# Attention over context and tail, Mamba block, dequantised feed-forward

A Trainium2 kernel in raw Bass, and a series of changes to it. Each change is traced through the code, then its result is given.

The kernel normalises 128 rows (the tail), projects keys and values for them and for 2048 context rows, and then runs attention, a Mamba block and a dequantised feed-forward on the sync, Pool, ScalarE, DVE and TensorE queues. For the key, value and query projections each operand is split into a high and a low float32r part. Pool splits context chunks of 256 columns into `HH[j % 2]` and `HL[j % 2]`, while ScalarE and DVE split the transposed tail into `x_nH` and `x_nL`. TensorE walks chunks `j` from 0 (the tail) to 8, fills `banks[n % 4]` and raises `kv_filled` once per part, and ScalarE and DVE empty the banks. Only the explicit semaphore waits order one engine against another.

## The inputs

The reference program's inputs, by name, type and shape:

~~~text
x: float32 [1, 128, 512]
ctx_4096: float32 [1, 2048, 512]
L0_xattn_Wq: float32 [1536, 512]
L0_xattn_Wk: float32 [384, 512]
L0_xattn_Wv: float32 [384, 512]
L0_xattn_Wo: float32 [512, 1536]
L0_attn_W_in: float32 [2048, 512]
L0_attn_conv_w: float32 [1024, 4]
L0_attn_conv_b: float32 [1024]
L0_attn_Wx: float32 [64, 1024]
L0_attn_dt_ln_w: float32 [32]
L0_attn_b_ln_w: float32 [16]
L0_attn_c_ln_w: float32 [16]
L0_attn_Wdt: float32 [1024, 32]
L0_attn_dt_bias: float32 [1024]
L0_attn_A: float32 [1024, 16]
L0_attn_D_param: float32 [1024]
L0_attn_W_out: float32 [512, 1024]
L0_ffn_gate_w: int32 [512, 1792]
L0_ffn_gate_z: int32 [4, 1792]
L0_ffn_gate_s: float32 [4, 1792]
L0_ffn_up_w: int32 [512, 1792]
L0_ffn_up_z: int32 [4, 1792]
L0_ffn_up_s: float32 [4, 1792]
L0_ffn_down_w: int32 [1792, 512]
L0_ffn_down_z: int32 [14, 512]
L0_ffn_down_s: float32 [14, 512]
~~~

## The kernel

This version passes the check below. Parts that the changes do not touch are left out, as marked.

~~~python
from contextlib import ExitStack
import concourse.bass as bass
from concourse import mybir
F32 = mybir.dt.float32
F32R = mybir.dt.float32r
I32 = mybir.dt.int32
ALU = mybir.AluOpType
ACT = mybir.ActivationFunctionType
AX_X = mybir.AxisListType.X
P = 128
T = 128
D = 512
KD = D // P
CTX = 2048
S = CTX + T
KV, G, HD = 4, 4, 96
HK = HD + 1
VW = HD + 2
CH = 256
NCH = 1 + CTX // CH
KT = S // P
NT = KV * KT
LAG = 4
NP = LAG + 1
DI = 1024
DT = DI // P
N = 16
R = 32
TAPS = 4
I = 1792
IT = I // P
GI = 4
ZC = 448
DVE_STEPS = ((2, 5, 8, 11, 14), (2, 5, 8, 11, 14), (2, 5, 8, 11, 14), (1, 3, 5, 7, 9, 11, 13, 15))
LATE = 7
DT_B_C = ((0, R), (R, R + N), (R + N, R + 2 * N))
SCALE = float(HD) ** -0.5
LN_EPS = 1e-5
RMS_EPS = 1e-6
def chunk_cols(j):
    return (CTX, CTX + T) if j == 0 else ((j - 1) * CH, j * CH)
def build(nc, A, out):
    with ExitStack() as ctx:
        count = [0]
        def sem(name):
            return ctx.enter_context(nc.semaphore(name))
        def bank(name):
            return ctx.enter_context(nc.psum_tensor(name, [P, 512], F32))
        def at(offset, name, shape, dt=F32):
            with ExitStack() as hold:
                if offset:
                    count[0] += 1
                    hold.enter_context(nc.sbuf_tensor(f"skip{count[0]}", [P, offset // 4], F32))
                return hold.enter_context(nc.sbuf_tensor(name, shape, dt))
        class Row:
            def __init__(self, start):
                self.at = start
            def put(self, name, shape, dt=F32):
                n = 4
                for s in shape[1:]:
                    n *= s
                t = at(self.at, name, shape, dt)
                self.at += (n + 31) // 32 * 32
                return t
# ... lines 65 to 81 left out
        zs = fixed.at
        x_nH, x_nL = [at(zs + 4 * D * i, f"x_n{c}", [P, KD, T], F32R) for i, c in enumerate("HL")]
        k_at = zs + 4096
        keys = Row(k_at)
        KH = keys.put("KH", [HK, KV, S], F32R)
        kl_at = keys.at
        KL = keys.put("KL", [HK, KV, S], F32R)
        vh_at = keys.at
        VH = keys.put("VH", [P, KV, KT, VW], F32R)
        vl_at = keys.at
        VL = keys.put("VL", [P, KV, KT, VW], F32R)
        q_at = keys.at
        QH = keys.put("QH", [HK, KV, G * T], F32R)
        QL = keys.put("QL", [HK, KV, G * T], F32R)
        r_at = keys.at
        proj = Row(r_at)
        WKH, WKL, WVH, WVL = [proj.put(n, [P, KD, KV * HD], F32R) for n in ("WKH", "WKL", "WVH", "WVL")]
        HH = [proj.put(f"HH{i}", [P, KD, CH], F32R) for i in range(2)]
        HL = [proj.put(f"HL{i}", [P, KD, CH], F32R) for i in range(2)]
# ... lines 101 to 103 left out
        WQL, WQH = [at(wr_at + i * (proj.at - wr_at) // 2, f"WQ{c}", [P, KD, G * HD], F32R)
                    for i, c in enumerate("LH")]
        att = Row(r_at)
        PR = [att.put(f"PR{i}", [P, G * T]) for i in range(3)]
        PH = [att.put(f"PH{i}", [P, G * T], F32R) for i in range(NP)]
        PL = [att.put(f"PL{i}", [P, G * T], F32R) for i in range(NP)]
        WO = [att.put(f"WO{i}", [HD, G, D]) for i in range(2)]
# ... lines 111 to 114 left out
        ZB = D * 4
# ... lines 116 to 134 left out
        sig = at(mid + 8192, "sig", [P, DT, T])
        d_diag = at(kl_at + tail + D * 4, "d_diag", [P, DT, P])
        dBu = [at(o, f"dBu{i}", [P, N, T]) for i, o in enumerate((vl_at, vl_at + 8192, q_at + 10240))]
        du = at(vl_at + 16384, "du", [P, DT, T])
        g_s = at(vl_at + 20480, "g_s", [P, DT, T])
        x_T = x_n[:, :].rearrange("p (k t) -> p k t", k=KD)
        small = Row(q_at + 2048)
        sp = small.put("sp", [P, R + 2 * N])
        sq = small.put("sq", [P, R + 2 * N])
        dt_t = small.put("dt_t", [R + 1, T])
        sp_h = small.put("sp_h", [P, 2 * N], F32R)
        sp_l = small.put("sp_l", [P, 2 * N], F32R)
        y2 = [at(q_at + 2048 + 512 * i, f"y2{i}", [P, T]) for i in range(2)]
        ffn = Row(r_at)
        f_sig = [ffn.put(f"f_sig{i}", [P, GI * T]) for i in range(2)]
        h_T = ffn.put("h_T", [P, IT, T])
        y_out = ffn.put("y_out", [P, D])
        banks = [bank(f"bank{i}") for i in range(8)]
        aux = [[banks[4], banks[5]], [banks[6], banks[7]]]
        names = (
            "x_in wk_in wv_in wo_in0 wo_in1 wout_in winu_in wing_in wx_in par_in ctx_in0 ctx_in1 wq_in wq_high wq_low xT_low "
            "z_in0 z_in1 z_in2 wgate_in wup_in wdn_in out_done "
            "consts pads stat_ok rstd_ok xn_ok wk_split wv_split ctx_split wraw_free wq_free raw_free "
            "kv_filled kv_high kv_free aux_filled0 aux_filled1 aux_free0 aux_free1 q_high xT_high wk_high "
            "proj_done q_ok max_ok negmax_ok s_filled exp_ok pl_pool pl_dve pv_ok head_done o_raw_ok sums_filled recip_ok x_acc ident_ok "
            "deq_sub deq_pool deq_dve nT_filled nT_act nT_dve u_filled g_filled conv_a conv_ok sil_a u_ok gsil_a gs_ok "
            "ssm_filled rms_ok spn_ok bc_split tr_filled dt_ok dt_one diag_ok delta_filled neg_ok nabs_ok dl_a delta_ok du_ok "
            "bb_filled bb_act bb_dve zero_ok dA_ok dBu_dve dBu_pool scan_ok yc_ok yc_pool y_filled y2_ok y2_used x2_ok "
            "gu_filled fs_a h_part h_ok gu_free down_filled fin_ok act_seq dve_seq"
        ).split()
        q = {n: sem(n) for n in names}
        aux_filled = [q["aux_filled0"], q["aux_filled1"]]
        aux_free = [q["aux_free0"], q["aux_free1"]]
        aux_items = []
        step_extra = {}
        def add_aux(item):
            aux_items.append(item)
        pre = {}
        pre[0] = [("q", 0)]
        for j in range(1, NCH):
            pre[j] = [("mx", 0, j - 1)]
            if j in (1, 4):
                pre[j].append(("q", (j + 2) // 3))
        pre[NCH - 1] += [("mx", 0, NCH - 1), ("q", KV - 1), ("nm", 0)]
        for step in range(NT + LAG):
            todo = []
            h, t = step // KT, step % KT
# ... lines 182 to 198 left out
        def aux_of(item):
            i = aux_index[item]
            return i % 2, i // 2
        def projected(h):
            pair, k = aux_of(("pr", h, 1))
            return aux_filled[pair], k + 1
        def piece(kind, g, c):
            if kind == "down":
                return w_dn[:, g, :] if g < IT - 1 else w_dnx[:, 0, :]
            return (w_gate if kind == "gate" else w_up)[:, g, c * ZC:(c + 1) * ZC]
        units = [u for h in range(KV) for u in units_of(h)]
        owner = [h for h in range(KV) for _ in units_of(h)]
        def zeros_at(u):
            return z_b[u % 3 if u % 3 < 2 else (2, 3, 3, 4)[owner[u]]]
        def scales_at(u):
            return s_b[u % 3 if u % 3 < 2 else (2, 3, 3, 4)[owner[u]]]
        def scaled_by_dve(u):
            kind, _, c = units[u]
            return kind == "down" or (owner[u] == KV - 2 and c % 2 == 1)
        def scaled(u):
            n = sum(scaled_by_dve(i) for i in range(u + 1))
            return (q["deq_dve"], n) if scaled_by_dve(u) else (q["deq_pool"], u + 1 - n)
        def deq_at(s):
            h, t = s // KT, s % KT
            return int(1 <= h < KV and 6 <= t < (KT if h < KV - 1 else 14))
        def on_dve(s):
            h, t = s // KT, s % KT
            return t in DVE_STEPS[h]
        def low_part(s):
            n = sum(on_dve(i) for i in range(s + 1))
            return (q["pl_dve"], n) if on_dve(s) else (q["pl_pool"], s + 1 - n)
        def u_bank(i):
            return banks[(0, 1, 6, 7)[i // 2]]
        def bcast(k):
            return ((B_b if k < 4 else C_b)[:, 4 * (k % 4):4 * (k % 4) + 4, :],
                    banks[(0, 1, 4, 5)[k % 4]][:, :].rearrange("p (i t) -> p i t", i=4))
        def parts_before(i):
            return i + (i > 0)
        block = ctx.enter_context(nc.Block())
        @block.sync
        def _(sp_q):
            def load(dst, src, s):
                sp_q.dma_start(dst, src).then_inc(q[s], 16)
# ... lines 242 to 247 left out
            for j in range(1, NCH):
                if j in (1, 2, 4, 6):
                    if nq == 0:
                        sp_q.wait_ge(q["wraw_free"], 1)
                    else:
                        sp_q.wait_ge(q["wq_free"], nq)
                    load(w_raw[0][:], A["wq"][:, :, nq * G * HD:(nq + 1) * G * HD], "wq_in")
# ... lines 255 to 270 left out
            def load_unit():
                nonlocal unit
                if unit >= 3:
                    sp_q.wait_ge(*scaled(unit - 3))
                if zeros_at(unit) is z_b[4]:
                    sp_q.wait_ge(*projected(KV - 1))
                kind, g, c = units[unit]
                n = D if kind == "down" else ZC
                for dst, src in ((zeros_at(unit), A[kind + "_z"]), (scales_at(unit), A[kind + "_s"])):
                    load(dst[:, 0:n], src[g:g + 1, c * n:(c + 1) * n].to_broadcast([P, n]), f"z_in{unit % 3}")
                unit += 1
# ... lines 282 to 296 left out
                while unit < len(units) and owner[unit] == h:
                    load_unit()
                if h == KV - 2:
                    load(w_inu[:], A["w_in"][:, :, 0:DI], "winu_in")
                if h + 2 < KV:
                    sp_q.wait_ge(*projected(h))
                    load(WO[h % 2][:], A["wo"][:, (h + 2) * G:(h + 3) * G, :], f"wo_in{h % 2}")
            sp_q.wait_ge(q["fin_ok"], 1)
            sp_q.dma_start(out, y_out[:]).then_inc(q["out_done"], 16)
            sp_q.wait_ge(q["out_done"], 16)
        @block.gpsimd
        def _(pool):
            pool.memset(ident[:], 0.0).then_inc(q["zero_ok"], 1)
            pool.memset(eps[:, 0:1], LN_EPS)
            pool.memset(eps[:, 1:2], RMS_EPS)
            pool.memset(neg_max[:], 0.0)
            pool.memset(one[:], 1.0)
            pool.wait_ge(q["zero_ok"], 1)
            pool.affine_select(out=ident[:], in_=ident[:], compare_op=ALU.not_equal, fill=1.0, base=0,
                               pattern=[[-1, P]], channel_multiplier=1).then_inc(q["consts"], 1)
            for j in range(1, NCH):
                b = (j - 1) % 2
                pool.wait_ge(q[f"ctx_in{b}"], 16 * ((j - 1) // 2 + 1))
                if j >= 3:
                    pool.wait_ge(q["kv_filled"], kv_items_upto(j - 2))
                pool.tensor_scalar(HH[j % 2][:], c_raw[b][:], 1.0, None, ALU.mult).then_inc(q["ctx_split"], 1)
                pool.wait_ge(q["ctx_split"], 2 * j - 1)
                pool.tensor_tensor(HL[j % 2][:], c_raw[b][:], HH[j % 2][:].bitcast(F32),
                                   ALU.subtract).then_inc(q["ctx_split"], 1)
                pool.wait_ge(q["ctx_split"], 2 * j)
                pool.sem_inc(q["raw_free"], 1)
                if j == 1:
                    for m, (cells, value) in enumerate(((KH[HD:HK, :, :], 1.0), (KL[HD:HK, :, :], 0.0),
                                                        (QL[HD:HK, :, :], 0.0), (VH[:, :, :, HD:VW], 1.0),
                                                        (VL[:, :, :, HD:VW], 0.0))):
                        pool.memset(cells.bitcast(F32), value).then_inc(q["pads"], 1)
                        pool.wait_ge(q["pads"], m + 1)
            unit = 0
            def scale_unit():
                nonlocal unit
                kind, g, c = units[unit]
                if not scaled_by_dve(unit):
                    pool.wait_ge(q["deq_sub"], unit + 1)
                    w = piece(kind, g, c)
                    pool.tensor_tensor(w, w, scales_at(unit)[:, 0:ZC], ALU.mult).then_inc(q["deq_pool"], 1)
                unit += 1
            for s in range(NT):
                if not on_dve(s):
# ... lines 345 to 347 left out
                    pool.tensor_tensor(PL[s % NP][:], PR[s % 3][:], PH[s % NP][:].bitcast(F32),
                                       ALU.subtract).then_inc(q["pl_pool"], 1)
                for _ in range(deq_at(s)):
                    scale_unit()
# ... lines 352 to 372 left out
        def _(act):
            def rstd(src, dst, e, scale=1.0):
                act.activation(dst, src, ACT.Ln, bias=e, scale=scale).then_inc(q["act_seq"], 1)
                seq[0] += 1
                act.wait_ge(q["act_seq"], seq[0])
                return act.activation(dst, dst, ACT.Exp, scale=-0.5)
            seq = [0]
            def chain(ins):
                ins.then_inc(q["act_seq"], 1)
                seq[0] += 1
                act.wait_ge(q["act_seq"], seq[0])
            def take_nT(k):
                act.wait_ge(q["nT_filled"], 2 * k)
                act.activation(x_T[:, 0:KD // 2, :], banks[4][:, 0:2 * T].rearrange("p (k t) -> p k t", k=2),
                               ACT.Copy).then_inc(q["nT_act"], 1)
            act.preload_act_table_set("natural_log_exp_and_others")
            act.wait_ge(q["consts"], 1)
            act.wait_ge(q["stat_ok"], 1)
            rstd(stats[:, 7:8], norm[:, 0:1], eps[:, 0:1]).then_inc(q["rstd_ok"], 1)
            def evac_aux(item):
                pair, k = aux_of(item)
                src = aux[pair][0]
                if item[0] == "q":
                    act.wait_ge(q["wq_in"], 16 * (item[1] + 1))
                    act.wait_ge(q["wraw_free"], 2)
                    if item[1] > 0:
                        act.wait_ge(q["wq_free"], item[1])
                    act.activation(WQH[:], w_raw[0][:], ACT.Copy).then_inc(q["wq_high"], 1)
                act.wait_ge(aux_filled[pair], k + 1)
                if item[0] == "xT":
                    v = src[:, :].rearrange("p (k t) -> p k t", k=KD)
                    act.activation(x_nH[:], v, ACT.Copy).then_inc(q["xT_high"], 1)
                elif item[0] == "q":
                    act.activation(QH[0:HD, item[1], :], src[0:HD, :], ACT.Copy).then_inc(q["q_high"], 1)
                elif item[0] == "nm":
                    act.activation(QH[HD:HK, item[1], :], src[HD:HK, :], ACT.Copy).then_inc(aux_free[pair], 1)
            act.wait_ge(q["wk_in"], 16)
            for half in range(2):
                k = slice(KD // 2 * half, KD // 2 * (half + 1))
                act.activation(WKH[:, k, :], w_raw[0][:, k, :], ACT.Copy).then_inc(q["wk_high"], 1)
            evac_aux(("xT",))
            n = 0
            for j in range(NCH):
                lo, hi = chunk_cols(j)
                for part in range(kv_parts(j)):
                    act.wait_ge(q["kv_filled"], n + 1)
                    src = banks[n % 4]
                    if part < 2:
                        for dst, v in key_moves(KH, src, part, lo, hi):
                            last = act.activation(dst, v, ACT.Copy)
                        last.then_inc(q["kv_high"], 1)
                    else:
                        v = src[:, 0:KV * HD].rearrange("p (h d) -> p h d", h=KV)
                        act.activation(VH[:, :, lo // P + part - 2, 0:HD], v, ACT.Copy).then_inc(q["kv_high"], 1)
                    n += 1
                for item in pre[j]:
                    if item[0] in ("q", "nm"):
                        evac_aux(item)
            for s in range(NT + LAG):
# ... lines 432 to 442 left out
                if s >= LAG and (s - LAG) % KT == KT - 1:
                    hd = (s - LAG) // KT
                    act.wait_ge(q["head_done"], hd + 1)
                    if hd >= 1:
                        act.wait_ge(*projected(hd - 1))
                    act.activation(o_raw[:], banks[2][0:HK, :], ACT.Copy).then_inc(q["o_raw_ok"], 1)
                for item in step_extra[s]:
                    if item[0] == "nm":
                        evac_aux(item)
            act.wait_ge(q["par_in"], 16 * 7)
            for i in range(DT):
                last = act.activation(d_diag[:, i, :], ident[:], ACT.Copy, scale=d_par[:, i:i + 1])
            last.then_inc(q["diag_ok"], 1)
            act.wait_ge(q["stat_ok"], 2)
            rstd(stats[:, 7:8], norm[:, 0:1], eps[:, 0:1]).then_inc(q["rstd_ok"], 1)
            take_nT(1)
            def sigmoid(dst, src):
                chain(act.activation(dst, src, ACT.Exp, scale=-1.0))
                chain(act.activation(dst, dst, ACT.Ln, bias=1.0))
                return act.activation(dst, dst, ACT.Exp, scale=-1.0)
# ... lines 463 to 468 left out
            def gate_sigmoid(half):
                act.wait_ge(q["g_filled"], half + 1)
                sigmoid(g_s[:, 4 * half:4 * half + 4, :],
                        banks[2 + half][:, :].rearrange("p (i t) -> p i t", i=4)).then_inc(q["gsil_a"], 1)
# ... lines 473 to 484 left out
            act.wait_ge(q["tr_filled"], 1)
            act.activation(dt_t[0:R, :], banks[5][0:R, 0:T], ACT.Copy).then_inc(q["dt_ok"], 1)
            gate_sigmoid(1)
            for half in range(2):
# ... lines 489 to 492 left out
            def take_bcast(k):
                act.wait_ge(q["bb_filled"], k + 1)
                dst, src = bcast(k)
                act.activation(dst, src, ACT.Copy).then_inc(q["bb_act"], 1)
            take_bcast(1)
            for i in range(DT):
# ... lines 499 to 520 left out
        def _(dve):
            seq = [0]
            def chain(ins):
                ins.then_inc(q["dve_seq"], 1)
                seq[0] += 1
                dve.wait_ge(q["dve_seq"], seq[0])
            def norm_rows(k):
                chain(dve.bn_stats(stats[:, 0:6], x_res[:]))
                dve.bn_aggr(stats[:, 6:8], stats[:, 0:6]).then_inc(q["stat_ok"], 1)
                dve.wait_ge(q["stat_ok"], k + 1)
                dve.wait_ge(q["rstd_ok"], k + 1)
                for half in range(2):
                    c = slice(half * D // 2, (half + 1) * D // 2)
                    dve.tensor_scalar(x_n[:, c], x_res[:, c], stats[:, 6:7], norm[:, 0:1],
                                      ALU.subtract, ALU.mult).then_inc(q["xn_ok"], 1)
            def take_nT(k):
                dve.wait_ge(q["nT_filled"], 2 * k)
                dve.tensor_copy(x_T[:, KD // 2:, :], banks[5][:, 0:2 * T].rearrange("p (k t) -> p k t",
                                                                                    k=2)).then_inc(q["nT_dve"], 1)
            dve.wait_ge(q["x_in"], 16)
            norm_rows(0)
            dve.wait_ge(q["consts"], 1)
            dve.tensor_copy(ident_r[:], ident[:]).then_inc(q["ident_ok"], 1)
            def wk_low(half):
                k = slice(KD // 2 * half, KD // 2 * (half + 1))
                dve.wait_ge(q["wk_high"], half + 1)
                dve.tensor_tensor(WKL[:, k, :], w_raw[0][:, k, :], WKH[:, k, :].bitcast(F32),
                                  ALU.subtract).then_inc(q["wk_split"], 1)
            wk_low(0)
            pair, k = aux_of(("xT",))
            dve.wait_ge(q["xT_high"], 1)
            dve.tensor_tensor(x_nL[:], aux[pair][0][:, :].rearrange("p (k t) -> p k t", k=KD),
                              x_nH[:].bitcast(F32), ALU.subtract).then_inc(q["xT_low"], 1)
            dve.wait_ge(q["xT_low"], 1)
            dve.sem_inc(aux_free[pair], 1)
            wk_low(1)
            dve.wait_ge(q["wk_split"], 2)
            dve.sem_inc(q["wraw_free"], 1)
            dve.wait_ge(q["wv_in"], 16)
            chain(dve.tensor_copy(WVH[:], w_raw[1][:]))
            chain(dve.tensor_tensor(WVL[:], w_raw[1][:], WVH[:].bitcast(F32), ALU.subtract))
            dve.sem_inc(q["wv_split"], 1)
            dve.sem_inc(q["wraw_free"], 1)
            def take_aux(item):
                pair, k = aux_of(item)
                a, b = aux[pair]
                if item[0] == "q":
                    dve.wait_ge(q["wq_high"], item[1] + 1)
                    dve.tensor_tensor(WQL[:], w_raw[0][:], WQH[:].bitcast(F32), ALU.subtract).then_inc(q["wq_low"], 1)
                if item == ("pr", item[1], 0):
                    dve.wait_ge(q["sums_filled"], item[1] + 1)
                    dve.reciprocal(r_sum[:], banks[3][:, 0:G]).then_inc(q["recip_ok"], 1)
                    dve.wait_ge(q["recip_ok"], item[1] + 1)
                dve.wait_ge(aux_filled[pair], k + 1)
                if item[0] == "pr":
                    for m, bk in enumerate((a, b)):
                        dve.scalar_tensor_tensor(x_res[:], bk[:, :], r_sum[:, 2 * item[2] + m:2 * item[2] + m + 1],
                                                 x_res[:], ALU.mult, ALU.add).then_inc(q["x_acc"], 1)
                        dve.wait_ge(q["x_acc"], G * item[1] + 2 * item[2] + m + 1)
                    dve.sem_inc(aux_free[pair], 1)
                elif item[0] == "q":
                    h = item[1]
                    dve.wait_ge(q["q_high"], h + 1)
                    dve.tensor_tensor(QL[0:HD, h, :], a[0:HD, :], QH[0:HD, h, :].bitcast(F32),
                                      ALU.subtract).then_inc(aux_free[pair], 1)
                elif item[0] == "mx":
                    _, h, j = item
                    lo, hi = chunk_cols(j)
                    w = hi - lo
                    for m, bk in enumerate((a, b)):
                        last = dve.tensor_reduce(part_max[:, 2 * m:2 * m + 2, j],
                                                 bk[:, 0:2 * w].rearrange("p (g t) -> p g t", g=2), AX_X, ALU.max)
                    last.then_inc(aux_free[pair], 1)
                    if j == NCH - 1:
                        dve.wait_ge(aux_free[pair], k + 1)
                        dve.tensor_reduce(neg_max[:, HD + G * h:HD + G * (h + 1)], part_max[:], AX_X, ALU.max,
                                          negate=True).then_inc(q["max_ok"], 1)
                        dve.wait_ge(q["max_ok"], h + 1)
            unit = 0
            def gate(half):
                sl = slice(4 * half, 4 * half + 4)
                dve.wait_ge(q["gsil_a"], half + 1)
                dve.tensor_tensor(g_s[:, sl, :], g_s[:, sl, :], banks[2 + half][:, :].rearrange("p (i t) -> p i t", i=4),
                                  ALU.mult).then_inc(q["gs_ok"], 1)
            def take_bcast(k):
                dve.wait_ge(q["bb_filled"], k + 1)
                dst, src = bcast(k)
                dve.tensor_copy(dst, src).then_inc(q["bb_dve"], 1)
            def zero_unit():
                nonlocal unit
                kind, g, c = units[unit]
                h = owner[unit]
                loads = h + 1 if (kind, g) != ("down", IT - 1) else KV + 1
                dve.wait_ge(q[{"gate": "wgate_in", "up": "wup_in", "down": "wdn_in"}[kind]], 16 * loads)
                dve.wait_ge(q[f"z_in{unit % 3}"], 32 * (unit // 3 + 1))
                w = piece(kind, g, c)
                n = D if kind == "down" else ZC
                dve.tensor_tensor(w, w.bitcast(I32), zeros_at(unit)[:, 0:n], ALU.subtract).then_inc(q["deq_sub"], 1)
                if scaled_by_dve(unit):
                    dve.wait_ge(q["deq_sub"], unit + 1)
# ... lines 621 to 623 left out
            for j in range(NCH):
                lo, hi = chunk_cols(j)
                for part in range(kv_parts(j)):
                    dve.wait_ge(q["kv_high"], n + 1)
                    src = banks[n % 4]
                    if part < 2:
                        for (dst, v), (high, _) in zip(key_moves(KL, src, part, lo, hi), key_moves(KH, src, part, lo, hi)):
                            last = dve.tensor_tensor(dst, v, high.bitcast(F32), ALU.subtract)
                        last.then_inc(q["kv_free"], 1)
                    else:
                        v = src[:, 0:KV * HD].rearrange("p (h d) -> p h d", h=KV)
                        kt = lo // P + part - 2
                        dve.tensor_tensor(VL[:, :, kt, 0:HD], v, VH[:, :, kt, 0:HD].bitcast(F32),
                                          ALU.subtract).then_inc(q["kv_free"], 1)
                    n += 1
                for item in pre[j]:
                    take_aux(item)
            dve.wait_ge(q["proj_done"], 1)
            for s in range(NT + LAG):
                h, t = s // KT, s % KT
                if s < NT and on_dve(s):
# ... lines 645 to 647 left out
                    dve.tensor_tensor(PL[s % NP][:], PR[s % 3][:], PH[s % NP][:].bitcast(F32),
                                      ALU.subtract).then_inc(q["pl_dve"], 1)
                for item in step_extra[s]:
                    if item[0] in ("mx", "pr"):
# ... lines 652 to 661 left out
            for p in range(DT // 2):
                dve.wait_ge(q["conv_a"], p + 1)
                former = seq[0]
                for shift in range(1, TAPS):
                    for i in (2 * p, 2 * p + 1):
# ... lines 667 to 673 left out
                        if shift < TAPS - 1:
                            tap.then_inc(q["dve_seq"], 1)
                            seq[0] += 1
                        else:
                            tap.then_inc(q["conv_ok"], 1)
            zero_unit()
# ... lines 680 to 691 left out
            chain(dve.tensor_copy(sp_h[:], sp[:, R:]))
            dve.tensor_tensor(sp_l[:], sp[:, R:], sp_h[:].bitcast(F32), ALU.subtract).then_inc(q["bc_split"], 1)
            for half in range(2):
                sl = slice(4 * half, 4 * half + 4)
# ... lines 696 to 721 left out
            def gate_out(i):
                dve.wait_ge(q["y_filled"], i + 1)
                if i >= 2:
                    dve.wait_ge(q["y2_used"], i - 1)
                dve.tensor_tensor(y2[i % 2][:], banks[6 + i % 2][:, 0:T], g_s[:, i, :], ALU.mult).then_inc(q["y2_ok"], 1)
            def scan(i, part, parts):
                n = slice(part * N // parts, (part + 1) * N // parts)
                flat = dBu[i % 3][:, n, :].rearrange("p n t -> p (n t)")
                dve.wait_ge(q["dA_ok"], 2 * i + 2 * (part + 1) // parts)
                dve.tensor_tensor_scan(flat, dA[i % 2][:, n, :].rearrange("p n t -> p (n t)"), flat, 0.0,
                                       ALU.mult, ALU.add).then_inc(q["scan_ok"], 1)
            def times_c(i, part, parts):
                n = slice(part * N // parts, (part + 1) * N // parts)
                dve.wait_ge(q["scan_ok"], parts_before(i) + part + 1)
                dve.tensor_tensor(dBu[i % 3][:, n, :], dBu[i % 3][:, n, :], C_b[:, n, :], ALU.mult).then_inc(q["yc_ok"], 1)
# ... lines 737 to 747 left out
            for i in range(1, DT - 1):
                dve.wait_ge(q["dBu_pool"], i)
                scan(i, 0, 1)
                if i >= 2:
                    gate_out(i - 2)
                times_c(i, 0, 1 if i < DT - 2 else 2)
            dve.wait_ge(q["dBu_pool"], DT - 1)
            for part in range(2):
# ... lines 756 to 769 left out
                chain(dve.tensor_tensor(f_sig[m % 2][:, 0:n], banks[2 * (m % 2)][:, 0:n], f_sig[m % 2][:, 0:n], ALU.mult))
                dve.tensor_tensor(hs, banks[2 * (m % 2) + 1][:, 0:n], f_sig[m % 2][:, 0:n],
                                  ALU.mult).then_inc(q["h_part"], 1)
            dve.wait_ge(q["down_filled"], 1)
            dve.tensor_tensor(y_out[:], banks[5][:, :], x_res[:], ALU.add).then_inc(q["fin_ok"], 1)
        @block.tensor
        def _(pe):
            def mm3(dst, wh, wl, xh, xl, start, stop):
                pe.matmul(dst, wh, xh, start=start, stop=False)
                pe.matmul(dst, wh, xl, start=False, stop=False)
                return pe.matmul(dst, wl, xh, start=False, stop=stop)
            def start_aux(item):
                pair, k = aux_of(item)
                if k >= 1:
                    pe.wait_ge(aux_free[pair], k)
                a, b = aux[pair]
                if item[0] == "xT":
                    pe.wait_ge(q["consts"], 1)
                    for k4 in range(KD):
                        pe.wait_ge(q["xn_ok"], 1 + k4 // 2)
                        last = pe.transpose(a[:, k4 * T:(k4 + 1) * T], x_n[:, k4 * P:(k4 + 1) * P], ident[:])
                elif item[0] == "q":
                    h = item[1]
                    pe.wait_ge(q["xT_low"], 1)
                    pe.wait_ge(q["wq_low"], h + 1)
                    for g in range(G):
                        c = slice(g * HD, (g + 1) * HD)
                        for k4 in range(KD):
                            last = mm3(a[0:HD, g * T:(g + 1) * T], WQH[:, k4, c], WQL[:, k4, c],
                                       x_nH[:, k4, :], x_nL[:, k4, :], k4 == 0, k4 == KD - 1)
                elif item[0] == "mx":
                    _, h, j = item
                    lo, hi = chunk_cols(j)
                    if h == 0:
                        pe.wait_ge(q["kv_high"], kv_items_upto(j - 1) + 1)
                    pe.wait_ge(q["q_high"], h + 1)
                    for g in range(G):
                        bk = (a, b)[g // 2]
                        w = hi - lo
                        last = pe.matmul(bk[:, (g % 2) * w:(g % 2 + 1) * w], QH[0:HD, h, g * T:(g + 1) * T],
                                         KH[0:HD, h, lo:hi], start=True, stop=True)
                elif item[0] == "nm":
                    h = item[1]
                    pe.wait_ge(q["max_ok"], h + 1)
                    for g in range(G):
                        c = G * h + g
                        last = pe.matmul(a[0:HK, g * T:(g + 1) * T], neg_max[:, c:c + HK], ident[:],
                                         start=True, stop=True)
                elif item[0] == "pr":
                    _, h, half = item
                    if half == 0:
                        pe.wait_ge(q["o_raw_ok"], h + 1)
                        pe.wait_ge(q[f"wo_in{h % 2}"], 16 * (h // 2 + 1))
                        if h >= 1:
                            pe.wait_ge(q["recip_ok"], h)
                        for g in range(G):
                            last = pe.matmul(banks[3][:, g:g + 1], o_raw[HD:HK, g * T:(g + 1) * T], one[HD:HK, :],
                                             start=True, stop=True)
                        last.then_inc(q["sums_filled"], 1)
                    for m, bk in enumerate((a, b)):
                        g = 2 * half + m
                        last = pe.matmul(bk[:, :], o_raw[0:HD, g * T:(g + 1) * T], WO[h % 2][:, g, :],
                                         start=True, stop=True)
                last.then_inc(aux_filled[pair], 1)
                if item[0] == "q" and item[1] + 1 < KV:
                    pe.wait_ge(aux_filled[pair], aux_of(item)[1] + 1)
                    pe.sem_inc(q["wq_free"], 1)
            start_aux(("xT",))
            n = 0
            for j in range(NCH):
                lo, hi = chunk_cols(j)
                w = hi - lo
                hh, hl = (HH[j % 2], HL[j % 2]) if j else (x_nH, x_nL)
                if j == 0:
                    pe.wait_ge(q["xT_low"], 1)
                else:
                    pe.wait_ge(q["ctx_split"], 2 * j)
                for part in range(kv_parts(j)):
                    if n >= 4:
                        pe.wait_ge(q["kv_free"], n - 3)
                    dst = banks[n % 4]
                    if part < 2:
                        for m in range(2 - part):
                            c = slice((2 * part + m) * P, (2 * part + m + 1) * P)
                            for k4 in range(KD):
                                if j == 0:
                                    pe.wait_ge(q["wk_split"], 1 + k4 // 2)
                                last = mm3(dst[:, m * w:(m + 1) * w], WKH[:, k4, c], WKL[:, k4, c],
                                           hh[:, k4, 0:w], hl[:, k4, 0:w], k4 == 0, k4 == KD - 1)
                    else:
                        if n == 2:
                            pe.wait_ge(q["wv_split"], 1)
                        c = slice((part - 2) * P, (part - 1) * P)
                        for k4 in range(KD):
                            last = mm3(dst[:, 0:KV * HD], hh[:, k4, c], hl[:, k4, c],
                                       WVH[:, k4, :], WVL[:, k4, :], k4 == 0, k4 == KD - 1)
                    last.then_inc(q["kv_filled"], 1)
                    n += 1
                for item in pre[j]:
                    start_aux(item)
                    if j == NCH - 1 and item[0] == "q":
                        pair, k = aux_of(item)
                        pe.wait_ge(aux_filled[pair], k + 1)
                        pe.sem_inc(q["proj_done"], 1)
            pe.wait_ge(q["kv_free"], n)
            pe.wait_ge(q["pads"], 5)
            for s in range(NT + LAG):
                h, t = s // KT, s % KT
                if s < NT:
                    if t == 0:
                        pair, k = aux_of(("nm", h))
                        pe.wait_ge(aux_free[pair], k + 1)
                    if s >= 2:
                        pe.wait_ge(q["exp_ok"], s - 1)
# ... lines 884 to 902 left out
            def transposes(k):
                for k4 in range(KD):
                    pe.wait_ge(q["xn_ok"], 2 * k + 1 + k4 // 2)
                    last = pe.transpose(banks[4 + k4 // 2][:, k4 % 2 * T:(k4 % 2 + 1) * T],
                                        x_n[:, k4 * P:(k4 + 1) * P], ident[:])
                    if k4 % 2 == 1:
                        last.then_inc(q["nT_filled"], 1)
            def half_ready(k, k4):
                pe.wait_ge(q[("nT_act", "nT_dve")[k4 // 2]], k)
# ... lines 912 to 939 left out
            def broadcast(k):
                if k >= 4:
                    pe.wait_ge(*((q["bb_act"], 1) if k == 5 else (q["bb_dve"], (1, 1, 2, 3)[k - 4])))
                for m in range(4):
                    n = 4 * k + m
                    dst = banks[(0, 1, 4, 5)[k % 4]][:, m * T:(m + 1) * T]
                    pe.matmul(dst, sp_h[:, n:n + 1].to_broadcast([P, P]), ident_r[:], start=True, stop=False)
                    last = pe.matmul(dst, sp_l[:, n:n + 1].to_broadcast([P, P]), ident_r[:], start=False, stop=True)
                last.then_inc(q["bb_filled"], 1)
# ... lines 949 to 959 left out
            def mamba_out(i):
                pe.wait_ge(q["y2_ok"], i + 1)
                if i == 0:
                    pe.wait_ge(q["gs_ok"], 2)
                    pe.wait_ge(q["wout_in"], 16)
                last = pe.matmul(banks[2][:, :], y2[i % 2][:], w_out[:, i, :], start=(i == 0), stop=(i == DT - 1))
                last.then_inc(q["y2_used"], 1)
# ... lines 967 to 984 left out
            def down(m):
                pe.wait_ge(q["h_part"], m + 1)
                pe.wait_ge(*scaled(units.index(("down", min(GI * m + GI, IT) - 1, 0))))
                for i in range(GI * m, min(GI * m + GI, IT)):
                    w = w_dn[:, i, :] if i < IT - 1 else w_dnx[:, 0, :]
                    last = pe.matmul(banks[5][:, :], h_T[:, i, :], w, start=(i == 0), stop=(i == IT - 1))
                if m == ffn_groups() - 1:
                    last.then_inc(q["down_filled"], 1)
# ... lines 993 to 1010 left out
def ffn_groups():
    return (IT + GI - 1) // GI
def kv_parts(j):
    return 3 if j == 0 else 2 + CH // P
def key_moves(dst, src, part, lo, hi):
    w = hi - lo
    if part == 0:
        moves = [(dst[0:HD, 0:2, lo:hi], src[0:HD, 0:2 * w].rearrange("p (h t) -> p h t", h=2))]
    else:
        moves = [(dst[0:HD, 2, lo:hi], src[0:HD, 0:w])]
    third = HD // (KV - 1)
    for m in range(2 - part):
        tile = 2 * part + m
        moves.append((dst[tile * third:(tile + 1) * third, KV - 1, lo:hi], src[HD:P, m * w:(m + 1) * w]))
    return moves
def kv_items_upto(j):
    return sum(kv_parts(i) for i in range(j + 1))
def down_tiles(h):
    lo = (h * KT * VW) // D
    hi = ((h + 1) * KT * VW) // D
    return lo, (IT if h == KV - 1 else hi)
def units_of(h):
    u = [(k, h, c) for k in ("gate", "up") for c in range(I // ZC)]
    lo, hi = down_tiles(h)
    return u + [("down", i, 0) for i in range(lo, hi)]
def kernel(**inputs):
# ... lines 1037 to 1039 left out
    def rows(a, parts=P):
        return np.ascontiguousarray(a.reshape(-1, parts, a.shape[-1]).transpose(1, 0, 2))
    v = {k: np.asarray(a) for k, a in inputs.items()}
    m = {k[8:] if k.startswith("L0_attn_") else k: a for k, a in v.items()}
    third = HD // (KV - 1)
    k_rows = [r for h in range(KV - 1) for r in (*range(h * HD, (h + 1) * HD),
# ... lines 1046 to 1074 left out
    for name, a in data.items():
        a = np.ascontiguousarray(a)
        arrays["in_" + name] = a
        aps[name] = nc.dram_tensor("in_" + name, a.shape, mybir.dt.from_np(a.dtype), kind="ExternalInput").ap()
    out = nc.dram_tensor("y", (T, D), F32, kind="ExternalOutput").ap()
# ... lines 1080 to 1083 left out
~~~

## The check

Each version is built for the chip and then run in the instruction-level simulator with its race detector on. The run must end, and the outputs must be finite and agree with the reference within bounds. A version can fail by a data race (a PSUM bank conflict among them), a semaphore race, a deadlock, NaN or inf, wrong values, a read of memory that it has not written, or a refusal by the build. The simulator fills memory that was never written with NaN and refuses most reads of bytes that still belong to an earlier tile.

## Change 1, to the kernel above

~~~diff
--- before.py
+++ after.py
@@ -155,7 +155,7 @@
             "x_in wk_in wv_in wo_in0 wo_in1 wout_in winu_in wing_in wx_in par_in ctx_in0 ctx_in1 wq_in wq_high wq_low xT_low "
             "z_in0 z_in1 z_in2 wgate_in wup_in wdn_in out_done "
             "consts pads stat_ok rstd_ok xn_ok wk_split wv_split ctx_split wraw_free wq_free raw_free "
-            "kv_filled kv_high kv_free aux_filled0 aux_filled1 aux_free0 aux_free1 q_high xT_high wk_high "
+            "kv_filled kv_high kv_free aux_filled0 aux_filled1 aux_free0 aux_free1 q_high xT_copy xT_high wk_high tail_low "
             "proj_done q_ok max_ok negmax_ok s_filled exp_ok pl_pool pl_dve pv_ok head_done o_raw_ok sums_filled recip_ok x_acc ident_ok "
             "deq_sub deq_pool deq_dve nT_filled nT_act nT_dve u_filled g_filled conv_a conv_ok sil_a u_ok gsil_a gs_ok "
             "ssm_filled rms_ok spn_ok bc_split tr_filled dt_ok dt_one diag_ok delta_filled neg_ok nabs_ok dl_a delta_ok du_ok "
@@ -317,7 +317,7 @@
             for j in range(1, NCH):
                 b = (j - 1) % 2
                 pool.wait_ge(q[f"ctx_in{b}"], 16 * ((j - 1) // 2 + 1))
-                if j >= 3:
+                if j >= 2:
                     pool.wait_ge(q["kv_filled"], kv_items_upto(j - 2))
                 pool.tensor_scalar(HH[j % 2][:], c_raw[b][:], 1.0, None, ALU.mult).then_inc(q["ctx_split"], 1)
                 pool.wait_ge(q["ctx_split"], 2 * j - 1)
@@ -401,7 +401,9 @@
                 act.wait_ge(aux_filled[pair], k + 1)
                 if item[0] == "xT":
                     v = src[:, :].rearrange("p (k t) -> p k t", k=KD)
-                    act.activation(x_nH[:], v, ACT.Copy).then_inc(q["xT_high"], 1)
+                    act.activation(HH[0][:, :, 0:T], v, ACT.Copy).then_inc(q["xT_high"], 1)
+                    act.wait_ge(q["xT_high"], 1)
+                    act.activation(x_nH[:], HH[0][:, :, 0:T].bitcast(F32), ACT.Copy).then_inc(q["xT_copy"], 1)
                 elif item[0] == "q":
                     act.activation(QH[0:HD, item[1], :], src[0:HD, :], ACT.Copy).then_inc(q["q_high"], 1)
                 elif item[0] == "nm":
@@ -549,10 +551,11 @@
             wk_low(0)
             pair, k = aux_of(("xT",))
             dve.wait_ge(q["xT_high"], 1)
-            dve.tensor_tensor(x_nL[:], aux[pair][0][:, :].rearrange("p (k t) -> p k t", k=KD),
-                              x_nH[:].bitcast(F32), ALU.subtract).then_inc(q["xT_low"], 1)
-            dve.wait_ge(q["xT_low"], 1)
+            dve.tensor_tensor(HL[0][:, :, 0:T], aux[pair][0][:, :].rearrange("p (k t) -> p k t", k=KD),
+                              HH[0][:, :, 0:T].bitcast(F32), ALU.subtract).then_inc(q["tail_low"], 1)
+            dve.wait_ge(q["tail_low"], 1)
             dve.sem_inc(aux_free[pair], 1)
+            dve.tensor_copy(x_nL[:], HL[0][:, :, 0:T].bitcast(F32)).then_inc(q["xT_low"], 1)
             wk_low(1)
             dve.wait_ge(q["wk_split"], 2)
             dve.sem_inc(q["wraw_free"], 1)
@@ -790,6 +793,7 @@
                         last = pe.transpose(a[:, k4 * T:(k4 + 1) * T], x_n[:, k4 * P:(k4 + 1) * P], ident[:])
                 elif item[0] == "q":
                     h = item[1]
+                    pe.wait_ge(q["xT_copy"], 1)
                     pe.wait_ge(q["xT_low"], 1)
                     pe.wait_ge(q["wq_low"], h + 1)
                     for g in range(G):
@@ -839,9 +843,9 @@
             for j in range(NCH):
                 lo, hi = chunk_cols(j)
                 w = hi - lo
-                hh, hl = (HH[j % 2], HL[j % 2]) if j else (x_nH, x_nL)
+                hh, hl = HH[j % 2], HL[j % 2]
                 if j == 0:
-                    pe.wait_ge(q["xT_low"], 1)
+                    pe.wait_ge(q["tail_low"], 1)
                 else:
                     pe.wait_ge(q["ctx_split"], 2 * j)
                 for part in range(kv_parts(j)):
~~~

The normalised tail's high and low parts are now made in `HH[0]` and `HL[0]`, read there by the first projections, and copied to `x_nH` and `x_nL`, with Pool waiting on `kv_filled` from its second chunk. Two things are to be checked: whether the DVE copy out of `HL[0]` precedes Pool's overwrite of it, and whether the ScalarE copy out of `HH[0]` precedes Pool's overwrite of it.

DVE's `dve.tensor_copy(x_nL[:], HL[0][:, :, 0:T].bitcast(F32))` stands ahead of `wk_low(1)` on one queue, which the Trainium skill's PSUM page calls strict FIFO. `wk_low(1)` takes `wk_split` to 2, and the `j == 0` key matmuls wait for `1 + k4 // 2`, which is 2 at the last `k4`. Pool's `j == 2` chunk, the first to write index 0, waits for `kv_items_upto(0)`, the 3 increments of those projections. The read of `HL[0]` is therefore over before Pool writes there.

ScalarE writes `HH[0][:, :, 0:T]`, raising `xT_high`, and then issues the copy to `x_nH`, which raises `xT_copy`. The three projections wait for `tail_low`, `wk_split` and `wv_split`. Behind these stand `xT_high` and `wk_high`, which ScalarE raises ahead of the copy. `xT_copy` is awaited only in `start_aux` for a query item, and `("q", 0)` follows the third `kv_filled` increment.

Pool is thus released without any link to the copy. Its `tensor_scalar` into `HH[0]` races with ScalarE's read, and context values can land in `x_nH`.

Verdict: it fails with a data race.

Result: the version failed with a data race.

~~~text
RaceCondition: Single-core race (core 0)
WRITE(HH0) without proper synchronization with prior op READ(HH0) which is Activation instruction #6, but this WRITE is only synchronized with Activation instructions through #5.
Prior Instruction I-554 : ACT Activation wait:S[xT_high]>=1 out=[dt.float32r@x_nH_set:[[512, 128], [1, 512]]] in=[dt.float32@HH0_set:[[1024, 128], [256, 4], [1, 128]], 0, 1, 0] func=ActivationFunctionType.Copy  update:S[xT_copy]++1
[cut]
~~~

## Change 2, to the kernel above

~~~diff
--- before.py
+++ after.py
@@ -155,7 +155,7 @@
             "x_in wk_in wv_in wo_in0 wo_in1 wout_in winu_in wing_in wx_in par_in ctx_in0 ctx_in1 wq_in wq_high wq_low xT_low "
             "z_in0 z_in1 z_in2 wgate_in wup_in wdn_in out_done "
             "consts pads stat_ok rstd_ok xn_ok wk_split wv_split ctx_split wraw_free wq_free raw_free "
-            "kv_filled kv_high kv_free aux_filled0 aux_filled1 aux_free0 aux_free1 q_high xT_high wk_high "
+            "kv_filled kv_high kv_free aux_filled0 aux_filled1 aux_free0 aux_free1 q_high xT_copy xT_high wk_high tail_low "
             "proj_done q_ok max_ok negmax_ok s_filled exp_ok pl_pool pl_dve pv_ok head_done o_raw_ok sums_filled recip_ok x_acc ident_ok "
             "deq_sub deq_pool deq_dve nT_filled nT_act nT_dve u_filled g_filled conv_a conv_ok sil_a u_ok gsil_a gs_ok "
             "ssm_filled rms_ok spn_ok bc_split tr_filled dt_ok dt_one diag_ok delta_filled neg_ok nabs_ok dl_a delta_ok du_ok "
@@ -317,7 +317,7 @@
             for j in range(1, NCH):
                 b = (j - 1) % 2
                 pool.wait_ge(q[f"ctx_in{b}"], 16 * ((j - 1) // 2 + 1))
-                if j >= 3:
+                if j >= 2:
                     pool.wait_ge(q["kv_filled"], kv_items_upto(j - 2))
                 pool.tensor_scalar(HH[j % 2][:], c_raw[b][:], 1.0, None, ALU.mult).then_inc(q["ctx_split"], 1)
                 pool.wait_ge(q["ctx_split"], 2 * j - 1)
@@ -401,7 +401,9 @@
                 act.wait_ge(aux_filled[pair], k + 1)
                 if item[0] == "xT":
                     v = src[:, :].rearrange("p (k t) -> p k t", k=KD)
-                    act.activation(x_nH[:], v, ACT.Copy).then_inc(q["xT_high"], 1)
+                    act.activation(HH[0][:, :, 0:T], v, ACT.Copy).then_inc(q["xT_high"], 1)
+                    act.wait_ge(q["xT_high"], 1)
+                    act.activation(x_nH[:], HH[0][:, :, 0:T].bitcast(F32), ACT.Copy).then_inc(q["xT_copy"], 1)
                 elif item[0] == "q":
                     act.activation(QH[0:HD, item[1], :], src[0:HD, :], ACT.Copy).then_inc(q["q_high"], 1)
                 elif item[0] == "nm":
@@ -549,10 +551,11 @@
             wk_low(0)
             pair, k = aux_of(("xT",))
             dve.wait_ge(q["xT_high"], 1)
-            dve.tensor_tensor(x_nL[:], aux[pair][0][:, :].rearrange("p (k t) -> p k t", k=KD),
-                              x_nH[:].bitcast(F32), ALU.subtract).then_inc(q["xT_low"], 1)
-            dve.wait_ge(q["xT_low"], 1)
+            dve.tensor_tensor(HL[0][:, :, 0:T], aux[pair][0][:, :].rearrange("p (k t) -> p k t", k=KD),
+                              HH[0][:, :, 0:T].bitcast(F32), ALU.subtract).then_inc(q["tail_low"], 1)
+            dve.wait_ge(q["tail_low"], 1)
             dve.sem_inc(aux_free[pair], 1)
+            dve.tensor_copy(x_nL[:], HL[0][:, :, 0:T].bitcast(F32)).then_inc(q["xT_low"], 1)
             wk_low(1)
             dve.wait_ge(q["wk_split"], 2)
             dve.sem_inc(q["wraw_free"], 1)
@@ -790,6 +793,7 @@
                         last = pe.transpose(a[:, k4 * T:(k4 + 1) * T], x_n[:, k4 * P:(k4 + 1) * P], ident[:])
                 elif item[0] == "q":
                     h = item[1]
+                    pe.wait_ge(q["xT_copy"], 1)
                     pe.wait_ge(q["xT_low"], 1)
                     pe.wait_ge(q["wq_low"], h + 1)
                     for g in range(G):
~~~

The tail's split is now made in `HH[0]` and `HL[0]` and copied to `x_nH` and `x_nL`, which the first projections still read, and Pool waits on `kv_filled` from its second chunk. Two things are to be checked: whether the copies out of `HH[0]` and `HL[0]` precede Pool's overwrite, and whether the `j == 0` matmuls read `x_nH` only after its copy completes.

The copy out of `HL[0]` raises `xT_low`, and the `j == 0` pass waits for it before giving the 3 `kv_filled` increments that Pool needs at `j == 2`. That copy precedes the overwrite. The copy out of `HH[0]` raises `xT_copy`, awaited only in the query branch of `start_aux`, which comes after those 3 increments. Pool's write to `HH[0]` is therefore not ordered behind it. Pool can reach this fault only after the `j == 0` matmuls, so their own reads come first.

For `j == 0`, `hh` is still `x_nH`, and the first matmul of `mm3` reads `x_nH[:, 0, 0:128]`. It waits for `xT_low` and for `wk_split` at 1. `xT_low` comes from DVE's copy, behind a subtraction that reads `HH[0]` and whose own wait is for `xT_high`. ScalarE raises `xT_high` when `HH[0]` is written, before it issues the copy into `x_nH`. `wk_split` at 1 rests on `wk_high` at 1, which is earlier still.

No wait on this path covers ScalarE's write of `x_nH`. TensorE's read races with it and can take `x_nH` before it is filled.

Verdict: it fails with a data race.

Result: the version failed with a data race.

~~~text
RaceCondition: Single-core race (core 0)
READ(x_nH) without proper synchronization with prior op WRITE(x_nH) which is Activation instruction #6, but this READ is only synchronized with Activation instructions through #5.
Prior Instruction I-554 : ACT Activation wait:S[xT_high]>=1 out=[dt.float32r@x_nH_set:[[512, 128], [1, 512]]] in=[dt.float32@HH0_set:[[1024, 128], [256, 4], [1, 128]], 0, 1, 0] func=ActivationFunctionType.Copy  update:S[xT_copy]++1
Current Instruction I-2062 :  PE Matmult wait:S[wk_split]>=1 out=[dt.float32@bank0_set:[[512, 128], [1, 128]]] in=[dt.float32r@x_nH_set:[[512, 128], [1, 128]], dt.float32r@WKH_set:[[1536, 128], [1, 128]]] start_tensor_calc=True stop_tensor_calc=False tile_size=(128, 128) tile_position=(0, 0) 
~~~

## Change 3, to the kernel above

This one passes the check and is taken as given; a later change starts from it.

~~~diff
--- before.py
+++ after.py
@@ -155,7 +155,7 @@
             "x_in wk_in wv_in wo_in0 wo_in1 wout_in winu_in wing_in wx_in par_in ctx_in0 ctx_in1 wq_in wq_high wq_low xT_low "
             "z_in0 z_in1 z_in2 wgate_in wup_in wdn_in out_done "
             "consts pads stat_ok rstd_ok xn_ok wk_split wv_split ctx_split wraw_free wq_free raw_free "
-            "kv_filled kv_high kv_free aux_filled0 aux_filled1 aux_free0 aux_free1 q_high xT_high wk_high "
+            "kv_filled kv_high kv_free aux_filled0 aux_filled1 aux_free0 aux_free1 q_high xT_copy xT_high wk_high tail_low "
             "proj_done q_ok max_ok negmax_ok s_filled exp_ok pl_pool pl_dve pv_ok head_done o_raw_ok sums_filled recip_ok x_acc ident_ok "
             "deq_sub deq_pool deq_dve nT_filled nT_act nT_dve u_filled g_filled conv_a conv_ok sil_a u_ok gsil_a gs_ok "
             "ssm_filled rms_ok spn_ok bc_split tr_filled dt_ok dt_one diag_ok delta_filled neg_ok nabs_ok dl_a delta_ok du_ok "
~~~

## Change 4, to the kernel above

~~~diff
--- before.py
+++ after.py
@@ -317,7 +317,7 @@
             for j in range(1, NCH):
                 b = (j - 1) % 2
                 pool.wait_ge(q[f"ctx_in{b}"], 16 * ((j - 1) // 2 + 1))
-                if j >= 3:
+                if j >= 2:
                     pool.wait_ge(q["kv_filled"], kv_items_upto(j - 2))
                 pool.tensor_scalar(HH[j % 2][:], c_raw[b][:], 1.0, None, ALU.mult).then_inc(q["ctx_split"], 1)
                 pool.wait_ge(q["ctx_split"], 2 * j - 1)
~~~

Pool now waits on `kv_filled` before splitting its second context chunk, where the wait previously began with the third. Two things are to be checked: whether `kv_filled` can reach `kv_items_upto(0)` without any work that Pool does after that wait, and whether the waits from the third chunk on still protect `HH[j % 2]` and `HL[j % 2]` from early reuse.

`kv_items_upto(0)` is `kv_parts(0)`, which is 3. TensorE gives these increments in its `j == 0` pass, which waits for `xT_low`, `wk_split` and `wv_split`, all raised by DVE; the `kv_free` wait begins at `n >= 4`. DVE needs `rstd_ok`, `xT_high` and `wk_high` from ScalarE, and loads into `x_res` and `w_raw`, which Pool's chunk loop never touches. From Pool the pass takes only `consts`, raised before that loop. Pool standing at `j == 2` holds back nothing that the count needs, and `ctx_split` has already reached 2 for TensorE's chunk 1.

From `j == 3` to `j == 8` the wait is for `kv_items_upto(j - 2)`, 7 up to 27, the same under either condition. The last readers of `HH[j % 2]` and `HL[j % 2]` are chunk `j - 2`'s matmuls. The Trainium skill's TensorE page says that matmuls complete in program order, so the count covers every one of them. At `j == 2` index 0 has no earlier reader, because chunk 0 uses `x_nH` and `x_nL`. The added wait there only delays the split.

Verdict: it passes the check.

Result: the version passed the check.

## Change 5, on top of change 3

~~~diff
--- before.py
+++ after.py
@@ -401,7 +401,9 @@
                 act.wait_ge(aux_filled[pair], k + 1)
                 if item[0] == "xT":
                     v = src[:, :].rearrange("p (k t) -> p k t", k=KD)
-                    act.activation(x_nH[:], v, ACT.Copy).then_inc(q["xT_high"], 1)
+                    act.activation(HH[0][:, :, 0:T], v, ACT.Copy).then_inc(q["xT_high"], 1)
+                    act.wait_ge(q["xT_high"], 1)
+                    act.activation(x_nH[:], HH[0][:, :, 0:T].bitcast(F32), ACT.Copy).then_inc(q["xT_copy"], 1)
                 elif item[0] == "q":
                     act.activation(QH[0:HD, item[1], :], src[0:HD, :], ACT.Copy).then_inc(q["q_high"], 1)
                 elif item[0] == "nm":
@@ -549,10 +551,11 @@
             wk_low(0)
             pair, k = aux_of(("xT",))
             dve.wait_ge(q["xT_high"], 1)
-            dve.tensor_tensor(x_nL[:], aux[pair][0][:, :].rearrange("p (k t) -> p k t", k=KD),
-                              x_nH[:].bitcast(F32), ALU.subtract).then_inc(q["xT_low"], 1)
-            dve.wait_ge(q["xT_low"], 1)
+            dve.tensor_tensor(HL[0][:, :, 0:T], aux[pair][0][:, :].rearrange("p (k t) -> p k t", k=KD),
+                              HH[0][:, :, 0:T].bitcast(F32), ALU.subtract).then_inc(q["tail_low"], 1)
+            dve.wait_ge(q["tail_low"], 1)
             dve.sem_inc(aux_free[pair], 1)
+            dve.tensor_copy(x_nL[:], HL[0][:, :, 0:T].bitcast(F32)).then_inc(q["xT_low"], 1)
             wk_low(1)
             dve.wait_ge(q["wk_split"], 2)
             dve.sem_inc(q["wraw_free"], 1)
@@ -790,6 +793,7 @@
                         last = pe.transpose(a[:, k4 * T:(k4 + 1) * T], x_n[:, k4 * P:(k4 + 1) * P], ident[:])
                 elif item[0] == "q":
                     h = item[1]
+                    pe.wait_ge(q["xT_copy"], 1)
                     pe.wait_ge(q["xT_low"], 1)
                     pe.wait_ge(q["wq_low"], h + 1)
                     for g in range(G):
@@ -839,9 +843,9 @@
             for j in range(NCH):
                 lo, hi = chunk_cols(j)
                 w = hi - lo
-                hh, hl = (HH[j % 2], HL[j % 2]) if j else (x_nH, x_nL)
+                hh, hl = HH[j % 2], HL[j % 2]
                 if j == 0:
-                    pe.wait_ge(q["xT_low"], 1)
+                    pe.wait_ge(q["tail_low"], 1)
                 else:
                     pe.wait_ge(q["ctx_split"], 2 * j)
                 for part in range(kv_parts(j)):
~~~

The tail's high and low parts are now made in `HH[0]` and `HL[0]`, read there by the first projections, and copied to `x_nH` and `x_nL`, while Pool's waits stay as they were. Two things are to be checked: whether Pool's `j == 2` split writes `HH[0]` and `HL[0]` only after the tail's last reader, and whether the query projection reads `x_nH` and `x_nL` only after both copies.

At `j == 2` Pool has `b` equal to 1 and waits for `ctx_in1` at 16; the `kv_filled` wait still stands under `if j >= 3:`. Its next instruction, `pool.tensor_scalar(HH[j % 2][:], c_raw[b][:], ...)`, writes all 256 columns of `HH[0]`. Pool's earlier waits are on `zero_ok`, `ctx_in0`, `ctx_split` and `pads`, which a load or Pool itself raises. In the version it starts from, chunk 0 read `x_nH` and `x_nL`, so index 0 was free. Now ScalarE puts the tail in columns 0 to 127 and copies it to `x_nH`, DVE subtracts it, and the `j == 0` matmuls read it. No signal of theirs reaches Pool before its write, which therefore races with ScalarE's copy out of `HH[0]`. Pool's write to `HL[0]` is just as unordered, but it waits for `ctx_split` at 3 and so comes second.

The copies raise `xT_copy` and `xT_low`, and `start_aux` waits for both at 1 before a query item's first `mm3`. That place holds, yet it orders only the copies' ends: `x_nH` can already carry context values.

Verdict: it fails with a data race.

Result: the version failed with a data race.

~~~text
RaceCondition: Single-core race (core 0)
WRITE(HH0) without proper synchronization with prior op READ(HH0) which is Activation instruction #6, but this WRITE is only synchronized with Activation instructions through #0.
Prior Instruction I-553 : ACT Activation wait:S[xT_high]>=1 out=[dt.float32r@x_nH_set:[[512, 128], [1, 512]]] in=[dt.float32@HH0_set:[[1024, 128], [256, 4], [1, 128]], 0, 1, 0] func=ActivationFunctionType.Copy  update:S[xT_copy]++1
[cut]
~~~
